# A change to a kernel

A Trainium2 kernel in Tile for eight cores. Each change is traced through the code before it is run; then its result is given, and at the end why.

## The inputs

From the reference program:

~~~python
kernel_name = 'mk_cond_resid_d2_seqx_r4_3406df'
~~~

The reference program's inputs, by name, type and shape, before any split over the cores:

~~~text
x: bfloat16 [8, 256, 512]
cond_2048: bfloat16 [8, 512]
L0_cond_W_emb: bfloat16 [512, 1024]
L0_cond_b_emb: bfloat16 [1024]
L0_cond_g_norm: bfloat16 [512]
L0_cond_W_qkv: bfloat16 [512, 1536]
L0_cond_g_q: bfloat16 [32]
L0_cond_g_k: bfloat16 [32]
L0_cond_W_out: bfloat16 [512, 512]
L1_cond_Wq: bfloat16 [16, 256, 16]
L1_cond_Wk: bfloat16 [16, 256, 16]
L1_cond_Wv: bfloat16 [16, 256, 16]
L1_cond_Wo: bfloat16 [256, 256]
~~~

## The kernel

This version passes the check below.

~~~python
from contextlib import ExitStack
from concourse import bass, mybir
from concourse.libnrt import (
    PhysicalAddress,
    get_dma_mask_from_physical,
    logical_to_physical_core_id,
)
BF = mybir.dt.bfloat16
F32 = mybir.dt.float32
ACT = mybir.ActivationFunctionType
OP = mybir.AluOpType
AX = mybir.AxisListType
ET = mybir.EngineType
CORES = 8
def input_shard_spec():
    b8 = ("core_a", "core_b", "hbm")
    return {"x": (b8, None, None), "cond_2048": (b8, None)}
def kernel(tc, ins, outs):
    nc = tc.nc
    out = outs[0]
    x, cond = ins["x"], ins["cond_2048"]
    with ExitStack() as st:
        P = st.enter_context(tc.sbuf_pool(name="sb", bufs=1))
        W = st.enter_context(tc.sbuf_pool(name="work", bufs=3))
        PS = st.enter_context(tc.psum_pool(name="ps", bufs=1))
        PQ = tc.psum_pool(name="pq", bufs=1)
        pqs = PQ.__enter__()
        def proj(c):
            return pqs.tile([128, 512], F32, name=f"proj{c}", tag=f"proj{c}", bufs=1)
        def pair(dtype=F32):
            n = 512 if dtype == F32 else 1024
            return PS.tile([128, n], dtype, name="pair", tag="pair", bufs=2)
        def av():
            return PS.tile([128, 512], F32, name="av", tag="av", bufs=1)
        def mix(dtype=F32):
            n = 512 if dtype == F32 else 1024
            return PS.tile([128, n], dtype, name="mix", tag="mix", bufs=1)
        every = P.tile([128, CORES, 1024], BF, name="every")
        osb = P.tile([128, 2, 2, 256], BF, name="osb")
        nc.scalar.preload_act_table_set("natural_log_exp_and_others")
        xs = P.tile([128, 2, 512], BF, name="xs")
        cst = P.tile([16, 128], BF, name="cst")
        cg = P.tile([2, 128], BF, name="cg")
        hrow = P.tile([1, 512], BF, name="hrow")
        wemb = P.tile([128, 4, 1024], BF, name="wemb")
        wqkv = P.tile([128, 4, 1536], BF, name="wqkv")
        wout = P.tile([128, 4, 512], BF, name="wout")
        w1 = P.tile([128, 2, 64], BF, name="w1")
        wo = P.tile([16, 16, 256], BF, name="wo")
        hbc = P.tile([128, 512], BF, name="hbc")
        ident = P.tile([128, 128], BF, name="ident")
        we = ins["L0_cond_W_emb"][:, :].rearrange("(c p) n -> p c n", p=128)
        wq = ins["L0_cond_W_qkv"][:, :].rearrange("(c p) n -> p c n", p=128)
        nc.gpsimd.memset(ident[:], 0.0)
        nc.gpsimd.affine_select(out=ident[:], in_=ident[:], compare_op=OP.not_equal, fill=1.0,
                                base=0, pattern=[[-1, 128]], channel_multiplier=1)
        nc.gpsimd.memset(w1[:], 0.0)
        with tc.manual_schedule(engines={ET.SP}):
            nc.sync.dma_start(out=xs[:, 0, :], in_=x[0, 0:128, :])
            nc.scalar.dma_start(out=xs[:, 1, :], in_=x[0, 128:256, :])
            nc.sync.dma_start(out=cst[0:4, :], in_=cond[:, :].rearrange("o (c p) -> (o c) p", p=128))
            nc.scalar.dma_start(out=cst[4:8, :], in_=ins["L0_cond_g_norm"][:].rearrange("(c p) -> c p", p=128))
            nc.scalar.dma_start(out=cst[8:16, :], in_=ins["L0_cond_b_emb"][:].rearrange("(c p) -> c p", p=128))
            for k in range(4):
                nc.sync.dma_start(out=wemb[:, k, :], in_=we[:, k, :])
            for hf in range(2):
                for i in range(2):
                    s = slice(i * 512 + hf * 256, i * 512 + hf * 256 + 256)
                    nc.sync.dma_start(out=wqkv[:, :, s], in_=wq[:, :, s])
                if hf == 0:
                    nc.sync.dma_start(out=wqkv[:, :, 1024:1536], in_=wq[:, :, 1024:1536])
            for i, n in enumerate("qkv"):
                d = (0, 32, 48)[i]
                nc.sync.dma_start(out=w1[:, :, d:d + 16], in_=ins["L1_cond_W" + n][1, :, :].rearrange("(c p) n -> p c n", p=128))
            nc.sync.dma_start(out=wout[:], in_=ins["L0_cond_W_out"][:, :].rearrange("(c p) n -> p c n", p=128))
            nc.sync.dma_start(out=wo[:], in_=ins["L1_cond_Wo"][:, :].rearrange("(g d) n -> d g n", d=16))
        nc.gpsimd.dma_start(out=hrow[:], in_=cond[:, :])
        for i, n in enumerate(("L0_cond_g_q", "L0_cond_g_k")):
            nc.gpsimd.dma_start(out=cg[i:i + 1, :].rearrange("o (r d) -> o r d", d=32),
                                in_=ins[n][:].rearrange("(o r d) -> o r d", o=1, r=1).broadcast_to([1, 4, 32]))
        warm = P.tile([128, 512], BF, name="warm")
        nc.vector.memset(warm[:], 0.0)
        eps = P.tile([128, 1], F32, name="eps")
        nc.vector.memset(eps[:], 1e-6)
        hsel = P.tile([128, 4], BF, name="hsel")
        nc.vector.memset(hsel[:], 0.0)
        for r in range(4):
            nc.vector.memset(hsel[32 * r:32 * r + 32, r:r + 1], 1.0 / 32)
        ones = P.tile([1, 128], BF, name="ones")
        nc.vector.memset(ones[:], 1.0)
        v = P.tile([128, 2, 16, 33], BF, name="v")
        nc.vector.memset(v[:, :, :, 32:33], 1.0)
        v1 = P.tile([128, 4, 17], BF, name="v1")
        nc.vector.memset(v1[:, :, 16:17], 1.0)
        qa = P.tile([128, 512], BF, name="qa")
        ka = P.tile([128, 512], BF, name="ka")
        nc.vector.memset(qa[:], 1.0)
        nc.vector.memset(ka[:], 0.0)
        ssq = P.tile([128, 2], F32, name="ssq")
        rstd = P.tile([128, 2], F32, name="rstd")
        lns = P.tile([128, 2], F32, name="lns")
        xn = P.tile([128, 2, 512], BF, name="xn")
        xT = P.tile([128, 4, 256], BF, name="xT")
        xm = P.tile([128, 4, 256], BF, name="xm")
        cc = P.tile([128, 8], F32, name="cc")
        ccol = P.tile([128, 4], BF, name="ccol")
        gcol = P.tile([128, 2], F32, name="gcol")
        gg = P.tile([128, 1], F32, name="gg")
        mod = P.tile([128, 8], F32, name="mod")
        amul = P.tile([128, 4], F32, name="amul")
        nbm = P.tile([128, 1], F32, name="nbm")
        b = P.tile([128, 512], F32, name="b")
        hmax = P.tile([128, 1], F32, name="hmax")
        pw = proj(0)
        def keep(n):
            for _ in range(n):
                nc.tensor.matmul(pw[:, 0:512], warm[:, 0:128], warm[:], start=True, stop=True)
        with tc.manual_schedule(engines={ET.PE, ET.Activation, ET.DVE}):
            keep(8)
            for t in range(2):
                junk = W.tile([128, 512], BF, name="junk")
                nc.scalar.activation(junk[:], xs[:, t, :], ACT.Square, accum_out=ssq[:, t:t + 1])
            nc.scalar.activation(lns[:], ssq[:], ACT.Ln, scale=1.0 / 512, bias=eps[:])
            nc.scalar.activation(rstd[:], lns[:], ACT.Exp, scale=-0.5)
            for t in range(2):
                nc.vector.tensor_scalar(xn[:, t, :], xs[:, t, :], rstd[:, t:t + 1], None, OP.mult)
            for h in range(2):
                pt = pair(BF)
                for i in range(2):
                    c = 2 * h + i
                    for t in range(2):
                        nc.tensor.transpose(pt[:, i * 256 + t * 128:i * 256 + (t + 1) * 128], xn[:, t, c * 128:(c + 1) * 128], ident[:])
                if h == 0:
                    nc.vector.tensor_copy(xT[:, 0:2, :].rearrange("p c q -> p (c q)"), pt[:, 0:512])
                else:
                    nc.scalar.copy(xT[:, 2:4, :].rearrange("p c q -> p (c q)"), pt[:, 0:512])
            pc = mix(BF)
            nc.tensor.transpose(pc[:, 0:8], cst[0:8, :], ident[0:8, 0:8])
            nc.vector.tensor_copy(ccol[:], pc[:, 0:4])
            nc.vector.tensor_copy(cc[:], pc[:, 0:8])
            ph = pair()
            nc.tensor.matmul(ph[:], ones[:], hrow[:], start=True, stop=True)
            pm = av()
            pmv = pm[:, 0:40].rearrange("p (c k) -> p c k", k=5)
            nc.tensor.matmul(pmv[:, :, 4], cst[:], ident[0:16, 8:16], start=True, stop=True)
            nc.scalar.copy(hbc[:], ph[:])
            pg = mix(BF)
            nc.tensor.transpose(pg[:, 0:2], cg[:], ident[0:2, 0:2])
            keep(2)
            for k in range(4):
                for c in range(8):
                    nc.tensor.matmul(pmv[:, c, k:k + 1], wemb[:, k, c * 128:(c + 1) * 128], ccol[:, k:k + 1],
                                     start=True, stop=True)
                keep((1, 1, 1, 4)[k])
            nc.vector.tensor_copy(gcol[:], pg[:, 0:2])
            nc.vector.tensor_tensor(gg[:], gcol[:, 0:1], gcol[:, 1:2], OP.mult)
            nc.vector.tensor_reduce(hmax[:], ph[:], AX.X, OP.max)
            nc.vector.tensor_scalar(nbm[:], hmax[:], 1.0, -1e30, OP.subtract, OP.mult)
            nc.vector.tensor_reduce(mod[:], pmv, AX.X, OP.add)
            nc.vector.scalar_tensor_tensor(amul[:], mod[:, 0:4], 1.0, cc[:, 4:8], OP.add, OP.mult)
            for c in range(4):
                if c == 2:
                    nc.scalar.activation(xm[:, c, :], xT[:, c, :], ACT.Identity, scale=amul[:, c:c + 1], bias=mod[:, 4 + c:5 + c])
                else:
                    nc.vector.tensor_scalar(xm[:, c, :], xT[:, c, :], amul[:, c:c + 1], mod[:, 4 + c:5 + c], OP.mult, OP.add)
        nc.gpsimd.tensor_scalar(b[:], hbc[:], 1.0, 1e30, OP.subtract, OP.mult)
        nc.gpsimd.tensor_copy(ka[32:33, :], b[32:33, :])
        b1 = P.tile([128, 512], BF, name="b1")
        b2 = P.tile([128, 512], BF, name="b2")
        r1 = P.tile([128, 512], F32, name="r1")
        nc.gpsimd.tensor_copy(b1[64:128, :], b[64:128, :])
        nc.gpsimd.tensor_tensor(ka[64:65, :], b[64:65, :], b1[64:65, :], OP.subtract)
        nc.gpsimd.tensor_tensor(r1[96:97, :], b[96:97, :], b1[96:97, :], OP.subtract)
        nc.gpsimd.tensor_copy(b2[96:97, :], r1[96:97, :])
        nc.gpsimd.tensor_tensor(ka[96:97, :], r1[96:97, :], b2[96:97, :], OP.subtract)
        for c in range(4):
            d = slice(c * 128, (c + 1) * 128)
            nc.gpsimd.tensor_tensor(wout[:, c, d], wout[:, c, d], ident[:], OP.add)
        woe = P.tile([16, 256], BF, name="woe")
        acc = P.tile([16, 8, 256], F32, name="acc")
        nc.gpsimd.tensor_tensor(acc[:], wo[:, 0:8, :], wo[:, 8:16, :], OP.add)
        nc.gpsimd.tensor_tensor(acc[:, 0:4], acc[:, 0:4], acc[:, 4:8], OP.add)
        nc.gpsimd.tensor_tensor(acc[:, 0:2], acc[:, 0:2], acc[:, 2:4], OP.add)
        nc.gpsimd.tensor_tensor(woe[:], acc[:, 0], acc[:, 1], OP.add)
        qk = P.tile([128, 4, 512], BF, name="qk")
        o = P.tile([128, 4, 2, 128], BF, name="o")
        live = {}
        def project(c):
            pq = live["pq", c] = proj(c)
            for i in range(2):
                for k in range(4):
                    nc.tensor.matmul(pq[:, i * 256:(i + 1) * 256],
                                     wqkv[:, k, i * 512 + c * 128:i * 512 + (c + 1) * 128], xm[:, k, :],
                                     start=(k == 0), stop=(k == 3))
        def evacuate(c):
            raw = live["raw", c] = W.tile([128, 512], F32, name="raw")
            nc.vector.tensor_copy(raw[:], live["pq", c][:])
        def square(c):
            sq = live["sq", c] = W.tile([128, 512], BF, name="sq")
            nc.scalar.activation(sq[:], live["raw", c][:], ACT.Square)
        def stats(*cs):
            n = len(cs)
            pss = mix()
            for i, c in enumerate(cs):
                for t in range(4):
                    d = i * 16 + t * 4
                    nc.tensor.matmul(pss[:, d:d + 4], live["sq", c][:, t * 128:(t + 1) * 128], hsel[:], start=True, stop=True)
            rs = W.tile([128, 16 * n], F32, name=f"rs{n}")
            nc.scalar.activation(rs[:], pss[:, 0:16 * n], ACT.Ln, bias=eps[:])
            nc.scalar.activation(rs[:], rs[:], ACT.Exp, scale=-0.5)
            for i, c in enumerate(cs):
                live["rs", c] = rs, i
            live["cs", cs[0]] = cs
        def split(c0):
            cs = live["cs", c0]
            n = len(cs)
            hi = W.tile([128, n, 4, 4, 1], BF, name=f"hi{n}")
            lo = W.tile([128, n, 4, 4, 1], BF, name=f"lo{n}")
            rv = live["rs", c0][0][:].rearrange("p (c t h o) -> p c t h o", c=n, t=4, o=1)
            nc.vector.tensor_copy(hi[:], rv)
            nc.vector.tensor_tensor(lo[:], rv, hi[:], OP.subtract)
            for i, c in enumerate(cs):
                live["hl", c] = hi[:, i], lo[:, i]
        def spread(c):
            pr = live["pr", c] = pair()
            for t in range(4):
                for n, part in enumerate(live["hl", c]):
                    for h in range(4):
                        nc.tensor.matmul(pr[32 * h:32 * h + 32, t * 128:(t + 1) * 128],
                                         part[:, t, h, :].broadcast_to([128, 32]), ident[:],
                                         start=(n == 0), stop=(n == 1))
        def normalize(c):
            raw, pr = live["raw", c], live["pr", c]
            nc.vector.scalar_tensor_tensor(qk[:, c, 0:256], raw[:, 0:256], gg[:], pr[:, 0:256], OP.mult, OP.mult)
            nc.vector.tensor_tensor(qk[:, c, 256:512], raw[:, 256:512], pr[:, 256:512], OP.mult)
        def values(t):
            pv = live["pv", t] = pair()
            for k in range(4):
                nc.tensor.matmul(pv[:], xm[:, k, t * 128:(t + 1) * 128], wqkv[:, k, 1024:1536],
                                 start=(k == 0), stop=(k == 3))
        def keep_values(t):
            nc.scalar.copy(v[:, t, :, 0:32], live["pv", t][:].rearrange("p (h d) -> p h d", d=32))
        def scores(c, p):
            S = big()
            Sv = S[:].rearrange("p (i j q) -> p i j q", i=2, j=2)
            for j in range(2):
                for i in range(2):
                    r = 2 * p + i
                    rr = slice(32 * r, 32 * r + 32)
                    nc.tensor.matmul(Sv[:, i, j, :], qk[rr, c, 256 + j * 128:256 + (j + 1) * 128], qk[rr, c, 0:256],
                                     start=True, stop=True)
            E = W.tile([128, 2, 2, 256], BF, name="E")
            nc.scalar.activation(E[:].rearrange("p i j q -> p (i j q)"), S[:], ACT.Exp, scale=32.0 ** -0.5)
            live["E", c, p] = E
        def weigh(c, p):
            E = live["E", c, p]
            if p == 0 and c:
                live["o", c] = av()
            pov = live["o", c][:, 0:264].rearrange("p (t h d) -> p t h d", t=2, h=4)
            for i in range(2):
                r = 2 * p + i
                for t in range(2):
                    for j in range(2):
                        nc.tensor.matmul(pov[:, t, r, :], E[:, i, j, t * 128:(t + 1) * 128], v[:, j, 4 * c + r, :],
                                         start=(j == 0), stop=(j == 1))
        def mean(c, lo, hi):
            n = hi - lo
            pov = live["o", c][:, 0:264].rearrange("p (t h d) -> p t h d", t=2, h=4)
            rz = W.tile([128, 2, n, 1], F32, name=f"rz{n}")
            nc.vector.reciprocal(rz[:], pov[:, :, lo:hi, 32:33])
            nc.vector.tensor_tensor(o[:, c, :, 32 * lo:32 * hi].rearrange("p t (h d) -> p t h d", h=n), pov[:, :, lo:hi, 0:32],
                                    rz[:].broadcast_to([128, 2, n, 32]), OP.mult)
        def filler(n):
            for i in range(n):
                nc.tensor.matmul(live["y"][i % 2][:, 0:256], warm[:, 0:128], warm[:, 0:256], start=False, stop=False)
        def filler_av(c, n):
            for i in range(n):
                nc.tensor.matmul(live["o", c][:, 264:512], warm[:, 0:128], warm[:, 0:248], start=True, stop=True)
        OG = P.tile([128, 4, 320], BF, name="OG")
        def turn(c):
            pt = mix()
            for t in range(2):
                nc.tensor.matmul(pt[:, t * 128:(t + 1) * 128], o[:, c, t, :], ident[:], start=True, stop=True)
            if c == 3:
                nc.scalar.copy(OG[:, c, 0:256], pt[:, 0:256])
                return
            to = nc.scalar.copy if c == 2 else nc.vector.tensor_copy
            for t in range(2):
                nc.tensor.matmul(pt[:, 256:320], o[:, c, t, :], w1[:, t, :], start=(t == 0), stop=(t == 1))
            to(OG[:, c, :], pt[:, 0:320])
        def compress(c):
            pg = mix()
            for t in range(2):
                nc.tensor.matmul(pg[:, 0:64], o[:, c, t, :], w1[:, t, :], start=(t == 0), stop=(t == 1))
            nc.vector.tensor_copy(OG[:, c, 256:320], pg[:, 0:64])
        def out_start():
            live["y"] = [pair(), pair()]
            for h in range(2):
                nc.tensor.matmul(live["y"][h][:], ident[:], xs[:, :, h * 256:h * 256 + 256], start=True, stop=False)
        def out_project(c, halves=(0, 1)):
            for h in halves:
                for t in range(2):
                    nc.tensor.matmul(live["y"][h][:, t * 256:(t + 1) * 256], OG[:, c, t * 128:(t + 1) * 128],
                                     wout[:, c, h * 256:h * 256 + 256], start=False, stop=False)
        with tc.manual_schedule(engines={ET.PE, ET.Activation, ET.DVE}):
            project(0)
            evacuate(0)
            square(0)
            project(1)
            evacuate(1)
            square(1)
            values(0)
            values(1)
            stats(0, 1)
            split(0)
            keep_values(0)
            keep_values(1)
            project(2)
            evacuate(2)
            square(2)
            spread(0)
            normalize(0)
            project(3)
            evacuate(3)
            stats(2)
            split(2)
        PQ.__exit__(None, None, None)
        PB = st.enter_context(tc.psum_pool(name="pb", bufs=1, reuse_waits="tile"))
        def big():
            return PB.tile([128, 1024], F32, name="big", tag="big", bufs=2)
        with tc.manual_schedule(engines={ET.PE, ET.Activation, ET.DVE}):
            scores(0, 0)
            square(3)
            spread(1)
            scores(0, 1)
            normalize(1)
            spread(2)
            normalize(2)
            live["o", 0] = av()
            stats(3)
            filler_av(0, 1)
            scores(1, 0)
            filler_av(0, 2)
            weigh(0, 0)
            filler_av(0, 4)
            split(3)
            scores(1, 1)
            weigh(0, 1)
            filler_av(0, 1)
            mean(0, 0, 4)
            spread(3)
            scores(2, 0)
            normalize(3)
            scores(2, 1)
            weigh(1, 0)
            weigh(1, 1)
            mean(1, 0, 4)
            turn(0)
            out_start()
            scores(3, 0)
            weigh(2, 0)
            scores(3, 1)
            weigh(2, 1)
            mean(2, 0, 4)
            out_project(0)
            turn(1)
            weigh(3, 0)
            S1 = [big(), big()]
            def p1_add(halves, lhs, rhs, start, stop):
                for h in halves:
                    nc.tensor.matmul(S1[h][0:48, 0:256], lhs, rhs[:, h * 256:h * 256 + 256], start=start, stop=stop)
            for t in range(2):
                p1_add((0,), w1[:, t, 0:48], xs[:, t, :], t == 0, False)
            weigh(3, 1)
            mean(3, 0, 4)
            turn(2)
            p1_add((0,), OG[:, 0, 256:304], wout[:, 0, :], False, False)
            for t in range(2):
                p1_add((1,), w1[:, t, 0:48], xs[:, t, :], t == 0, False)
            p1_add((1,), OG[:, 0, 256:304], wout[:, 0, :], False, False)
            p1_add((0, 1), OG[:, 1, 256:304], wout[:, 1, :], False, False)
            compress(3)
            for c in (2, 3):
                p1_add((0, 1), OG[:, c, 256:304], wout[:, c, :], False, c == 3)
            def put_q(h):
                nc.scalar.activation(qa[0:16, h * 256:h * 256 + 256], S1[h][0:16, 0:256], ACT.Copy, scale=0.25)
            def put_k(h):
                nc.vector.tensor_tensor(ka[0:16, h * 256:h * 256 + 256], S1[h][32:48, 0:256],
                                        hbc[0:16, h * 256:h * 256 + 256], OP.mult)
            put_q(0)
            put_k(1)
            turn(3)
            put_q(1)
            put_k(0)
            pv1 = av()
            for a in range(4):
                ss = slice(a * 128, (a + 1) * 128)
                for t in range(2):
                    nc.tensor.matmul(pv1[:, a * 16:(a + 1) * 16], xs[:, t, ss], w1[:, t, 48:64], start=(t == 0), stop=False)
                for c in range(4):
                    nc.tensor.matmul(pv1[:, a * 16:(a + 1) * 16], wout[:, c, ss], OG[:, c, 304:320], start=False, stop=(c == 3))
            nc.vector.tensor_copy(v1[:, :, 0:16], pv1[:, 0:64].rearrange("p (a d) -> p a d", d=16))
            E1 = [P.tile([128, 4, 256], BF, name=f"E1_{h}") for h in range(2)]
            hn = [P.tile([128, 2, 16], BF, name=f"hn{h}") for h in range(2)]
            hT = [P.tile([16, 256], BF, name=f"hT{h}") for h in range(2)]
            rz1 = [P.tile([128, 2, 1], F32, name=f"rz1_{h}") for h in range(2)]
            def scores1(h):
                for k in range(4):
                    nc.tensor.matmul(S1[h][:, k * 256:(k + 1) * 256], ka[0:97, k * 128:(k + 1) * 128],
                                     qa[0:97, h * 256:h * 256 + 256], start=True, stop=True)
                nc.scalar.activation(E1[h][:].rearrange("p k q -> p (k q)"), S1[h][:], ACT.Exp, bias=nbm[:])
            def filler_s(h, n):
                for _ in range(n):
                    nc.tensor.matmul(S1[h][:, 0:256], warm[:, 0:128], warm[:, 0:256], start=True, stop=True)
            def weigh1(h):
                po1 = av()
                po1v = po1[:, 0:34].rearrange("p (a d) -> p a d", d=17)
                for a in range(2):
                    for k in range(4):
                        nc.tensor.matmul(po1v[:, a, :], E1[h][:, k, a * 128:(a + 1) * 128], v1[:, k, :],
                                         start=(k == 0), stop=(k == 3))
                nc.vector.reciprocal(rz1[h][:], po1v[:, :, 16:17])
                nc.vector.tensor_tensor(hn[h][:], po1v[:, :, 0:16], rz1[h][:].broadcast_to([128, 2, 16]), OP.mult)
            def turn1(h):
                pht = mix(BF)
                for a in range(2):
                    nc.tensor.transpose(pht[0:16, a * 128:(a + 1) * 128], hn[h][:, a, :], ident[:])
                nc.vector.tensor_tensor(hT[h][:], pht[0:16, 0:256], hbc[0:16, h * 256:h * 256 + 256], OP.mult)
            def finish1(h):
                for e in range(2):
                    nc.tensor.matmul(live["y"][h][:, e * 256:(e + 1) * 256], woe[:, e * 128:(e + 1) * 128], hT[h][:],
                                     start=False, stop=(e == 1))
                nc.scalar.copy(osb[:, h].rearrange("p c s -> p (c s)"), live["y"][h][:])
            scores1(0)
            scores1(1)
            out_project(1)
            weigh1(0)
            out_project(2, (0,))
            out_project(3, (0,))
            turn1(0)
            weigh1(1)
            out_project(2, (1,))
            finish1(0)
            turn1(1)
            out_project(3, (1,))
            finish1(1)
        ov = out[:, :, :].rearrange("r (c p) (h s) -> p h r c s", p=128, h=2)
        ev = every[:].rearrange("p r (h c s) -> p h r c s", h=2, c=2)
        with tc.collective(replica_groups=[list(range(CORES))], shared_outs=[every[:]], sems=14) as cc_:
            for arm in tc.SwitchCoreId([ET.Pool, ET.SP, ET.Activation], n=512):
                rank = arm.logical % CORES
                root = logical_to_physical_core_id(arm.logical - rank, arm.node_id_4, trn_type="TRN2")
                if rank == 0:
                    cc_.wait_entry_barrier(synchronizes=[every[:]])
                    nc.sync.dma_start(out=ov[:, 0, 0], in_=osb[:, 0])
                    for h in range(2):
                        if h == 1:
                            nc.sync.dma_start(out=ov[:, 1, 0], in_=osb[:, 1])
                        for r in range(1, CORES):
                            src = logical_to_physical_core_id(arm.logical + r, arm.node_id_4, trn_type="TRN2")
                            lanes = bin(get_dma_mask_from_physical(src, root)).count("1")
                            cc_.wait_inc(cc_.sems[h * 7 + r - 1], lanes, acquire=[every[:, r, h * 512:(h + 1) * 512]])
                            eng = nc.scalar if r % 2 else nc.sync
                            eng.dma_start(out=ov[:, h, r], in_=ev[:, h, r])
                else:
                    pa = PhysicalAddress.from_phys(root, node_id=arm.node_id_4)
                    m = get_dma_mask_from_physical(arm.pa.phys, root)
                    for h in range(2):
                        cc_.remote_dma(every[:, rank, h * 512:(h + 1) * 512], osb[:, h].rearrange("p c s -> p (c s)"),
                                       remote_sem=cc_.sems[h * 7 + rank - 1],
                                       pid=pa.pnc, routing_id=pa.rid, dma_engine_mask=m)
~~~

## The check

Each version is built for the chip and then run in the instruction-level simulator with its race detector on. The run must end, and the outputs must be finite and agree with the reference within bounds. A version can fail by a data race, a semaphore race, a deadlock, NaN or inf, wrong values, a read of memory that it has not written, or a refusal by the build. The simulator fills memory that was never written with NaN and refuses most reads of bytes that still belong to an earlier tile. Tile gives a tile its slot at its first write; tiles of one tag take their slots in the order in which the code first writes them, while other ready work may be reordered; a deadlock over slots is found when the kernel is built. The race detector takes semaphore waits and drains, with what follows from them, as order. Queue order serves between TensorE's matmuls and transposes, except in the row-tile case below; on another engine it does not order a compute instruction's write after an earlier compute instruction's read, whatever the distance. It also counts as data races, when nothing orders them, two engines on one PSUM bank and 32-partition quadrant, reads included; two matmuls from different row tiles of one tiling mode into one bank and quadrant; and two Pool instructions in which different Q7 cores both read or both write the same 16 partitions, the cores being counted from each operand's start partition. A wait on an engine's compute instruction covers its earlier compute instructions. Most reads of SBUF or PSUM bytes last written under another tensor's name are refused, padding included.

## Change 1, to the kernel above

~~~diff
--- before.py
+++ after.py
@@ -14,7 +14,7 @@
 CORES = 8
 def input_shard_spec():
     b8 = ("core_a", "core_b", "hbm")
-    return {"x": (b8, None, None), "cond_2048": (b8, None)}
+    return {"x": (b8, None, None), "L0_cond_W_emb": (None, b8), "L0_cond_b_emb": (b8,)}
 def kernel(tc, ins, outs):
     nc = tc.nc
     out = outs[0]
@@ -39,30 +39,31 @@
         osb = P.tile([128, 2, 2, 256], BF, name="osb")
         nc.scalar.preload_act_table_set("natural_log_exp_and_others")
         xs = P.tile([128, 2, 512], BF, name="xs")
-        cst = P.tile([16, 128], BF, name="cst")
+        gn = P.tile([4, 128], BF, name="gn")
+        cond8 = P.tile([8, 512], BF, name="cond8")
+        brow = P.tile([1, 128], BF, name="brow")
         cg = P.tile([2, 128], BF, name="cg")
         hrow = P.tile([1, 512], BF, name="hrow")
-        wemb = P.tile([128, 4, 1024], BF, name="wemb")
+        wemb = P.tile([128, 4, 128], BF, name="wemb")
         wqkv = P.tile([128, 4, 1536], BF, name="wqkv")
         wout = P.tile([128, 4, 512], BF, name="wout")
         w1 = P.tile([128, 2, 64], BF, name="w1")
         wo = P.tile([16, 16, 256], BF, name="wo")
         hbc = P.tile([128, 512], BF, name="hbc")
         ident = P.tile([128, 128], BF, name="ident")
-        we = ins["L0_cond_W_emb"][:, :].rearrange("(c p) n -> p c n", p=128)
+        we = ins["L0_cond_W_emb"][:, :].rearrange("(p k) n -> p k n", k=4)
         wq = ins["L0_cond_W_qkv"][:, :].rearrange("(c p) n -> p c n", p=128)
         nc.gpsimd.memset(ident[:], 0.0)
         nc.gpsimd.affine_select(out=ident[:], in_=ident[:], compare_op=OP.not_equal, fill=1.0,
                                 base=0, pattern=[[-1, 128]], channel_multiplier=1)
         nc.gpsimd.memset(w1[:], 0.0)
         with tc.manual_schedule(engines={ET.SP}):
+            nc.sync.dma_start(out=wemb[:], in_=we)
+            nc.scalar.dma_start(out=cond8[:], in_=cond[:, :])
             nc.sync.dma_start(out=xs[:, 0, :], in_=x[0, 0:128, :])
-            nc.scalar.dma_start(out=xs[:, 1, :], in_=x[0, 128:256, :])
-            nc.sync.dma_start(out=cst[0:4, :], in_=cond[:, :].rearrange("o (c p) -> (o c) p", p=128))
-            nc.scalar.dma_start(out=cst[4:8, :], in_=ins["L0_cond_g_norm"][:].rearrange("(c p) -> c p", p=128))
-            nc.scalar.dma_start(out=cst[8:16, :], in_=ins["L0_cond_b_emb"][:].rearrange("(c p) -> c p", p=128))
-            for k in range(4):
-                nc.sync.dma_start(out=wemb[:, k, :], in_=we[:, k, :])
+            nc.scalar.dma_start(out=brow[:], in_=ins["L0_cond_b_emb"][:].rearrange("(o n) -> o n", o=1))
+            nc.sync.dma_start(out=xs[:, 1, :], in_=x[0, 128:256, :])
+            nc.scalar.dma_start(out=gn[:], in_=ins["L0_cond_g_norm"][:].rearrange("(c p) -> c p", p=128))
             for hf in range(2):
                 for i in range(2):
                     s = slice(i * 512 + hf * 256, i * 512 + hf * 256 + 256)
@@ -74,7 +75,8 @@
                 nc.sync.dma_start(out=w1[:, :, d:d + 16], in_=ins["L1_cond_W" + n][1, :, :].rearrange("(c p) n -> p c n", p=128))
             nc.sync.dma_start(out=wout[:], in_=ins["L0_cond_W_out"][:, :].rearrange("(c p) n -> p c n", p=128))
             nc.sync.dma_start(out=wo[:], in_=ins["L1_cond_Wo"][:, :].rearrange("(g d) n -> d g n", d=16))
-        nc.gpsimd.dma_start(out=hrow[:], in_=cond[:, :])
+        me = nc.gpsimd.partition_id()
+        nc.gpsimd.dma_start(out=hrow[:], in_=cond[bass.ds(me, 1), :])
         for i, n in enumerate(("L0_cond_g_q", "L0_cond_g_k")):
             nc.gpsimd.dma_start(out=cg[i:i + 1, :].rearrange("o (r d) -> o r d", d=32),
                                 in_=ins[n][:].rearrange("(o r d) -> o r d", o=1, r=1).broadcast_to([1, 4, 32]))
@@ -86,6 +88,8 @@
         nc.vector.memset(hsel[:], 0.0)
         for r in range(4):
             nc.vector.memset(hsel[32 * r:32 * r + 32, r:r + 1], 1.0 / 32)
+        ident32 = P.tile([8, 8], F32, name="ident32")
+        nc.vector.tensor_copy(ident32[:], ident[0:8, 0:8])
         ones = P.tile([1, 128], BF, name="ones")
         nc.vector.memset(ones[:], 1.0)
         v = P.tile([128, 2, 16, 33], BF, name="v")
@@ -102,8 +106,10 @@
         xn = P.tile([128, 2, 512], BF, name="xn")
         xT = P.tile([128, 4, 256], BF, name="xT")
         xm = P.tile([128, 4, 256], BF, name="xm")
-        cc = P.tile([128, 8], F32, name="cc")
-        ccol = P.tile([128, 4], BF, name="ccol")
+        cc = P.tile([128, 4], F32, name="cc")
+        embT = P.tile([128, 4, 8], BF, name="embT")
+        mine = P.tile([8, 128], F32, name="mine")
+        modr = P.tile([8, 128], F32, name="modr")
         gcol = P.tile([128, 2], F32, name="gcol")
         gg = P.tile([128, 1], F32, name="gg")
         mod = P.tile([128, 8], F32, name="mod")
@@ -116,7 +122,20 @@
             for _ in range(n):
                 nc.tensor.matmul(pw[:, 0:512], warm[:, 0:128], warm[:], start=True, stop=True)
         with tc.manual_schedule(engines={ET.PE, ET.Activation, ET.DVE}):
-            keep(8)
+            keep(5)
+            pc = mix(BF)
+            for k in range(4):
+                nc.tensor.transpose(pc[:, k * 8:(k + 1) * 8], cond8[:, k::4], ident[0:8, 0:8])
+            nc.vector.tensor_copy(embT[:].rearrange("p k b -> p (k b)"), pc[:, 0:32])
+            pm = av()
+            nc.tensor.matmul(pm[0:8, 0:128], ones[:, 0:8], brow[:], start=True, stop=False)
+            for k in range(4):
+                nc.tensor.matmul(pm[0:8, 0:128], embT[:, k, :], wemb[:, k, :], start=False, stop=(k == 3))
+            nc.vector.tensor_copy(mine[:], pm[0:8, 0:128])
+        with tc.collective(replica_groups=[list(range(CORES))], shared_outs=[modr[:]], sems=1) as ca:
+            inc = ca.remote_dma_broadcast_einops(modr[:], mine[:], remote_sem=ca.sems[0], rearrange="R S n -> S R n")
+            ca.wait_inc(ca.sems[0], inc, acquire=[modr[:]])
+        with tc.manual_schedule(engines={ET.PE, ET.Activation, ET.DVE}):
             for t in range(2):
                 junk = W.tile([128, 512], BF, name="junk")
                 nc.scalar.activation(junk[:], xs[:, t, :], ACT.Square, accum_out=ssq[:, t:t + 1])
@@ -124,6 +143,10 @@
             nc.scalar.activation(rstd[:], lns[:], ACT.Exp, scale=-0.5)
             for t in range(2):
                 nc.vector.tensor_scalar(xn[:, t, :], xs[:, t, :], rstd[:, t:t + 1], None, OP.mult)
+            pn = mix(BF)
+            nc.tensor.transpose(pn[:, 0:4], gn[:], ident[0:4, 0:4])
+            nc.vector.tensor_copy(cc[:], pn[:, 0:4])
+            keep(4)
             for h in range(2):
                 pt = pair(BF)
                 for i in range(2):
@@ -134,35 +157,21 @@
                     nc.vector.tensor_copy(xT[:, 0:2, :].rearrange("p c q -> p (c q)"), pt[:, 0:512])
                 else:
                     nc.scalar.copy(xT[:, 2:4, :].rearrange("p c q -> p (c q)"), pt[:, 0:512])
-            pc = mix(BF)
-            nc.tensor.transpose(pc[:, 0:8], cst[0:8, :], ident[0:8, 0:8])
-            nc.vector.tensor_copy(ccol[:], pc[:, 0:4])
-            nc.vector.tensor_copy(cc[:], pc[:, 0:8])
-            ph = pair()
-            nc.tensor.matmul(ph[:], ones[:], hrow[:], start=True, stop=True)
+            keep(4)
             pm = av()
-            pmv = pm[:, 0:40].rearrange("p (c k) -> p c k", k=5)
-            nc.tensor.matmul(pmv[:, :, 4], cst[:], ident[0:16, 8:16], start=True, stop=True)
-            nc.scalar.copy(hbc[:], ph[:])
-            pg = mix(BF)
-            nc.tensor.transpose(pg[:, 0:2], cg[:], ident[0:2, 0:2])
-            keep(2)
-            for k in range(4):
-                for c in range(8):
-                    nc.tensor.matmul(pmv[:, c, k:k + 1], wemb[:, k, c * 128:(c + 1) * 128], ccol[:, k:k + 1],
-                                     start=True, stop=True)
-                keep((1, 1, 1, 4)[k])
-            nc.vector.tensor_copy(gcol[:], pg[:, 0:2])
-            nc.vector.tensor_tensor(gg[:], gcol[:, 0:1], gcol[:, 1:2], OP.mult)
-            nc.vector.tensor_reduce(hmax[:], ph[:], AX.X, OP.max)
-            nc.vector.tensor_scalar(nbm[:], hmax[:], 1.0, -1e30, OP.subtract, OP.mult)
-            nc.vector.tensor_reduce(mod[:], pmv, AX.X, OP.add)
-            nc.vector.scalar_tensor_tensor(amul[:], mod[:, 0:4], 1.0, cc[:, 4:8], OP.add, OP.mult)
+            nc.tensor.matmul(pm[:, 0:8], modr[:], ident32[:], start=True, stop=True)
+            keep(4)
+            nc.vector.tensor_copy(mod[:], pm[:, 0:8])
+            nc.vector.scalar_tensor_tensor(amul[:], pm[:, 0:4], 1.0, cc[:], OP.add, OP.mult)
             for c in range(4):
                 if c == 2:
                     nc.scalar.activation(xm[:, c, :], xT[:, c, :], ACT.Identity, scale=amul[:, c:c + 1], bias=mod[:, 4 + c:5 + c])
                 else:
                     nc.vector.tensor_scalar(xm[:, c, :], xT[:, c, :], amul[:, c:c + 1], mod[:, 4 + c:5 + c], OP.mult, OP.add)
+            pg = mix(BF)
+            nc.tensor.transpose(pg[:, 0:2], cg[:], ident[0:2, 0:2])
+            nc.vector.tensor_copy(gcol[:], pg[:, 0:2])
+            nc.vector.tensor_tensor(gg[:], gcol[:, 0:1], gcol[:, 1:2], OP.mult)
         nc.gpsimd.tensor_scalar(b[:], hbc[:], 1.0, 1e30, OP.subtract, OP.mult)
         nc.gpsimd.tensor_copy(ka[32:33, :], b[32:33, :])
         b1 = P.tile([128, 512], BF, name="b1")
@@ -310,6 +319,11 @@
             evacuate(1)
             square(1)
             values(0)
+            ph = pair()
+            nc.tensor.matmul(ph[:], ones[:], hrow[:], start=True, stop=True)
+            nc.vector.tensor_copy(hbc[:], ph[:])
+            nc.vector.tensor_reduce(hmax[:], hbc[:], AX.X, OP.max)
+            nc.vector.tensor_scalar(nbm[:], hmax[:], 1.0, -1e30, OP.subtract, OP.mult)
             values(1)
             stats(0, 1)
             split(0)
~~~

### Trace

1. Hunks in order.
   - Shard spec: `cond_2048` becomes whole. `L0_cond_W_emb` is split by column and `L0_cond_b_emb` by element, eight ways.
   - Tiles: `cst` is replaced by `gn` [4,128], `cond8` [8,512] and `brow` [1,128]. `wemb` shrinks to [128,4,128], and `we` uses row order `(p k)`.
   - Loads: new order on SP and Activation.
   - `hrow` comes from `cond[bass.ds(me, 1), :]`.
   - `ident32` [8,8] F32 is added.
   - `cc` becomes [128,4]; `embT`, `mine` and `modr` are added; `ccol` goes.
   - First PE block: `keep(5)`, four transposes into `mix`, five matmuls into `av`, and a copy to `mine`. A collective with one semaphore then fills `modr`, and a new block opens.
   - `pn` transpose into `mix`, copied to `cc`.
   - The old `pc`, `ph`, `pmv`, `hbc`, `pg`, `gcol`, `hmax` and `nbm` group is removed. In its place come a transpose of `modr` by matmul, `mod`, `amul`, and `pg` and `gg` moved later.
   - `ph`, `hbc`, `hmax` and `nbm` reappear between `values(0)` and `values(1)`.

2. Shapes of the embedding. Eight shards of 1024 columns give 128 columns, so `we` is 512 rows by 128 and `(p k)` with k=4 gives [128,4,128]. At k=0, partition p of `wemb` holds row 4p; at k=3 it holds 4p+3. `cond8[:, k::4]` is [8,128] with element p equal to column 4p+k. The transpose puts that on partition p of `pc[:, k*8:(k+1)*8]`, so contraction partner and row agree for k=0, 1, 2 and 3. Output is 8 batch rows by 128 columns, which `pm[0:8, 0:128]` holds.

3. Accumulation in `pm`. The bias matmul with `ones[:, 0:8]` (K=1, M=8) and `brow` has `start=True`. The four others have `start=False`, in the same bank and quadrant, with no second start between them. The Trainium skill's PSUM page says a matmul without the first flag adds where the bit is set, and the bias matmul sets it on columns 0 to 127. The sum is cond times W plus b.

4. Transposes in `pc`. Each is 2-byte with 8 outputs per row, an even count starting at byte 0, 16, 32 or 48. All are aligned words, so each element lands where it is named. Each clears bits, but nothing accumulates in that bank.

5. Does the exchange deliver the right rows? Core S holds `mine[R, n]`: batch row R, column chunk S. `"R S n -> S R n"` with `modr` as [8,128] reads as row R sent to core R and placed at row S. Core R then has chunk S on partition S. `matmul(pm[:, 0:8], modr[:], ident32[:])` gives `pm[n, S]`, both operands F32. Columns 0 to 3 are the scale chunks and 4 to 7 the shift chunks, matching `mod[:, 4 + c:5 + c]`. The batch row of a core is its rank, as the split of `x` also has it. The internals of `remote_dma_broadcast_einops` and its entry ordering are not printed, so nothing is claimed for them.

6. Operands of the new vector work. `scalar_tensor_tensor(amul, pm[:, 0:4], 1.0, cc, ...)` has one PSUM tensor and one SBUF tensor, within the one-PSUM-input limit. `tensor_copy(ident32, ident[0:8, 0:8])` is an SBUF conversion after the Pool writes of `ident`, a tracked dependency. `gn` [4,128] gives `pn[:, 0:4]`, an even count, and `cc` is written before `amul` reads it.

7. PSUM tags. `mix` has one slot, used in turn by `pc`, `pn` and `pg`, each copied out before the next first write. `av` is used by `pm` and again by the second `pm`; the copy to `mine` precedes. `pair` has two slots: the `pt` pair, then `values(0)`, `ph`, `values(1)`. `pv` of `values(0)` takes one slot and `ph` the other. `values(1)` then needs the slot of `pv` 0, whose reader is `keep_values(0)`.

8. Can that last demand be met? In the manual block that opens with `project(0)`, PE order is `values(0)`, `ph`, `values(1)`, `stats(0, 1)`. Activation order is `square(0)`, `square(1)`, the Ln and Exp of `stats(0, 1)`, then `keep_values(0)`. The `values(1)` matmul waits for the slot released by `keep_values(0)`. On Activation that copy stands after the `stats` Ln, which reads `pss`. The `pss` matmuls stand on PE after `values(1)`. The order thus closes a circle: `values(1)` → `keep_values(0)` → Ln of `stats` → `stats` matmuls → `values(1)`. The passing code had only two `pair` tiles here, `values(0)` and `values(1)`, so it had no such demand.

9. Check of the slot rotation in step 8. `bufs=2` allows two live tiles. Before this block the last `pair` tiles are the two `pt`, both copied to `xT`. Live then are `pv` 0 and `ph`. `ph` has one reader, `nc.vector.tensor_copy(hbc[:], ph[:])`; `hmax` now reads `hbc`. If slots are taken from a free pool, `values(1)` can use the slot `ph` releases once that copy is done, with no need of `keep_values(0)`. The Tile description says slots come from a free pool, so the circle of step 8 is broken: the vector queue reaches the copy after `evacuate(1)`, which depends only on `project(1)`. Under strict rotation it would hold. The deadlock is possible, not certain.

10. Who writes `hbc` before its first read? The old writer `nc.scalar.copy(hbc[:], ph[:])` stood in the first PE block. That line is gone. The new and only writer is `nc.vector.tensor_copy(hbc[:], ph[:])`, after `values(0)` in the later block. The reader `nc.gpsimd.tensor_scalar(b[:], hbc[:], 1.0, 1e30, ...)` did not move; it stands just after the first PE blocks, before `project` is even defined. In code order the read comes before the only write.

11. Does dependency tracking repair that order? Dependencies follow the access history as traced. At the Pool read there is no earlier write of `hbc`, so no read-after-write edge arises. The later copy becomes a write after a read and is made to follow the Pool instruction. The read therefore precedes the write on every schedule. `hbc` has no slot either, since a slot comes at the first write. Whatever bytes are read were never written as `hbc`.

12. Consequence. If the run reaches it, `b` takes NaN over 128 by 512, then `ka[32:33]`, `b1`, `r1` and `ka[96:97]` follow. The read itself comes first and is what the check refuses.

13. Remaining places. `hrow` by `bass.ds(me, 1)` takes one row of eight, `me` from the Pool queue that issues the DMA. `nbm` is written well before `scores1`. `gg` is written before `normalize(0)`. `hbc` in `put_k` and `turn1` is read after the new writer.

14. Weighing. Certain on every schedule is the Pool read of `hbc` ahead of its only writer. The slot circle around `values(1)` is only possible, and a builder refusal of a tile read before its first write is another face of the same fault. The forecast is that this version fails by reading `hbc` before anything has written it.

Verdict before the run: it reads memory that it has not written, or goes out of bounds (chance of passing: 3 in 100).

### Result

The version read memory that it had not written, or went out of bounds.

~~~text
concourse.bass_interp.WorkerFailure: Worker process crashed during simulation: 2 (exit code 1), 8 (exit code 1)
Worker 2 raised RuntimeError: Attempt to read data for sbuf tensor hbc_120 (id: 19) accessed memory that's uninitialized
(The other workers' errors are in this exception's `raised`, and on stderr.)
~~~

## Trying a fix

Steps 10 and 11 found it: `hbc_120`, id 19, in worker 2's message is the `hbc` that Pool reads for `b`. Both crashed workers show exit code 1; the message omits worker 8's error. The `ph` group must precede that read; placed there, it also removes step 8's slot question.

~~~diff
--- before.py
+++ after.py
@@ -173,4 +173,9 @@
             nc.vector.tensor_copy(gcol[:], pg[:, 0:2])
             nc.vector.tensor_tensor(gg[:], gcol[:, 0:1], gcol[:, 1:2], OP.mult)
+            ph = pair()
+            nc.tensor.matmul(ph[:], ones[:], hrow[:], start=True, stop=True)
+            nc.vector.tensor_copy(hbc[:], ph[:])
+            nc.vector.tensor_reduce(hmax[:], hbc[:], AX.X, OP.max)
+            nc.vector.tensor_scalar(nbm[:], hmax[:], 1.0, -1e30, OP.subtract, OP.mult)
         nc.gpsimd.tensor_scalar(b[:], hbc[:], 1.0, 1e30, OP.subtract, OP.mult)
         nc.gpsimd.tensor_copy(ka[32:33, :], b[32:33, :])
@@ -320,9 +325,4 @@
             square(1)
             values(0)
-            ph = pair()
-            nc.tensor.matmul(ph[:], ones[:], hrow[:], start=True, stop=True)
-            nc.vector.tensor_copy(hbc[:], ph[:])
-            nc.vector.tensor_reduce(hmax[:], hbc[:], AX.X, OP.max)
-            nc.vector.tensor_scalar(nbm[:], hmax[:], 1.0, -1e30, OP.subtract, OP.mult)
             values(1)
             stats(0, 1)
~~~

The copy into `hbc` now precedes the Pool read in code order, so that read waits for it. The `pair` sequence becomes two `pt`, `ph`, then the two value tiles; even under strict rotation `values(1)` waits only for the copy of `ph`. No tile or byte is added. The exchange into `modr`, its row order and the row picked by `me` may still hide a second fault, which is the main risk. Chance of passing: 82 in 100.

The patched version passed the check.

The run confirms that the Pool read of `hbc` now follows its writer and that nothing later in the check was hidden behind it; the patched version was not run on a chip. The patch cures the fault. It gives up the place of the `ph` group between `values(0)` and `values(1)`, so its matmul now stands ahead of `project(0)`. Moving the Pool mask lines behind the later block, before `scores1`, was another place to mend, untested.

## Why change 1 failed

The deciding rule is the stated check's: a Pool compute instruction's read of SBUF bytes that nothing has written is refused. Tile orders a read only after writes already traced. Before the change, `nc.scalar.copy(hbc[:], ph[:])` was traced ahead of the Pool work and gave that read a write to wait for.

On a chip (not run) SBUF would hand over leftover bytes. These flow through `b` into rows 32, 64 and 96 of `ka`, the mask terms that `scores1` multiplies by the ones in `qa`. The second layer's scores would be wrong with no error raised.

The trace in hindsight. The forecast before the run was right; steps 10 and 11 decided it.

Step 7 is false in "`values(1)` then needs the slot of `pv` 0", and step 8 in "The order thus closes a circle". `pair` has two slots, and the one `ph` frees after its vector copy serves `values(1)`, as step 9 then corrected.

The first result settles step 14's doubts. The message comes from simulation, so the build found no slot deadlock and did not refuse the early read. The patched version has no such demand, since `ph` no longer stands between `values(0)` and `values(1)`.

Step 5 left the broadcast's internals open; the patched version keeps that exchange and passed.

To carry over. When a change moves the write of a tile to a later block, list every reader of that tile on all engines, Pool work between the blocks included, and check that each still comes after a write in traced order.
